# A change to a kernel

A Trainium2 kernel in raw Bass. Each change is traced through the code before it is run; then its result is given, and at the end why.

## The inputs

The reference program's inputs, by name, type and shape:

~~~text
L0_attn_x: float32 [4, 1024, 128]
L0_attn_w_qkv: float32 [128, 16, 192]
L0_attn_w_out: float32 [16, 64, 128]
L0_ffn_attention_mask: float32 [4, 1, 512, 512]
L0_ffn_position_ids: int32 [4, 512]
L0_ffn_router_w: float32 [128, 1]
L0_ffn_router_b: float32 [1]
L0_ffn_wq: float32 [128, 128]
L0_ffn_wk: float32 [128, 128]
L0_ffn_wv: float32 [128, 128]
L0_ffn_wo: float32 [128, 128]
L0_ffn_w1: float32 [128, 512]
L0_ffn_w2: float32 [512, 128]
L0_ffn_ln1: float32 [128]
L0_ffn_ln2: float32 [128]
L0_c: float32 [4, 128]
L0_wmod: float32 [128, 768]
L1_attn_Wq: float32 [128, 128]
L1_attn_bq: float32 [128]
L1_attn_Wk: float32 [128, 128]
L1_attn_bk: float32 [128]
L1_attn_Wv: float32 [128, 128]
L1_attn_bv: float32 [128]
L1_attn_Wo: float32 [128, 128]
L1_attn_bo: float32 [128]
L1_ffn_router_w: float32 [8, 128]
L1_ffn_expert_weights: float32 [8, 128, 128]
L1_c: float32 [4, 128]
L1_wmod: float32 [128, 768]
~~~

## The kernel

This version passes the check below. Parts that the changes do not touch are left out, as marked.

~~~python
from contextlib import ExitStack
import numpy as np
import concourse.bass as bass
from concourse import mybir
from concourse.alu_op_type import AluOpType as ALU
ACT = mybir.ActivationFunctionType
AX = mybir.AxisListType.X
F32 = mybir.dt.float32
BF16 = mybir.dt.bfloat16
I32 = mybir.dt.int32
P = 128
D = 128
B = 4
S = 1024
T = S // P
HALF = S // 2
# ... lines 17 to 26 left out
E = 8
# ... lines 28 to 38 left out
NP = H // 2
# ... lines 40 to 65 left out
UNITS = NG * C
UI = 32
NI1 = UNITS * UI
US = UI // 2
STEPS1 = UNITS * US
LEAD = 24
# ... lines 72 to 90 left out
def uses_of_pairs1(b):
    order = []
    for k in range(-LEAD, STEPS1):
        if k + LEAD < STEPS1:
            order.append(("max", k + LEAD))
        if k + LEAD in ROWS_AT:
            order.append(("row", ROWS_AT[k + LEAD]))
        if k in CTX_AT:
            order.append(("ctx", CTX_AT[k]))
        if k in OUT_AT and b + 1 < B:
            order.append(("out", OUT_AT[k]))
        for step in LATE_STEPS[b].get(k, ()) if b in LATE_STEPS else ():
            if step[0][0] != "~":
# ... lines 104 to 110 stand in the diff
            "o_s", "o_sT", "wo0", "~h2", "hn2", "w1f", "w2f", "sct0", "sct1"]
PREP = ["~lnc_a", "~lnc_b", "lnc0", "lnc1", "pj0", "pj1", "rt0", "rt1", "pj2", "pj3", "rt2", "rt3", "v1_0", "v1_1", "~split"]
VALUES1 = ["v1_0", "v1_1"]
LNA = ["~lna_a", "~lna_b", "lna0", "lna1"]
NSLOT = NP * NI
def prep_of(b):
    return PREP if b < B - 1 else ["~" + s if s in VALUES1 else s for s in PREP]
# ... lines 118 to 135 stand in the diff
    first, last = (12, 82) if a == 1 else (1, 82)
    for n, step in enumerate(steps):
        slots[first + n * (last - first) // len(steps)].append(step)
# ... lines 139 to 144 left out
    if a >= 2:
        slots[0].insert(0, ("ctx7", a - 2))
    for c in range(C):
# ... lines 148 to 155 stand in the diff
        if step[0][0] != "~":
            k = first + n * (last - first) // banked
            n += 1
            at.setdefault(k, []).append(step)
# ... lines 160 to 166 stand in the diff
def side_order():
    order = chain_of(-1)
    for a in range(B):
        for steps in SLOT_STEPS[a]:
# ... lines 171 to 177 stand in the diff
def shape_constants():
# ... lines 179 to 219 left out
def adaln_kernel(nc, i, out):
# ... lines 221 to 224 left out
    with ExitStack() as ctx:
# ... lines 226 to 237 left out
        ones_bf = sb("ones_bf", [P, P], BF16)
# ... lines 239 to 261 left out
        experts = stage[:, S:2 * S].rearrange("p (e d) -> p e d", e=E)
        xs3 = [sb(f"x_b{n}", [P, T, D]) for n in range(3)]
        h_room = sb("h", [P, T, D + 2])
        h, extra = h_room[:, :, 0:D], h_room[:, :, D:D + 2]
        hTs = [sb(f"hT{n}", [P, S]) for n in range(2)]
        mod0 = [sb(f"mod0{n}", [P, 4, D]) for n in range(2)]
        mod1 = sb("mod1", [P, 2, D])
# ... lines 269 to 279 left out
        q_bf = sb("q_bf", [P, S], BF16)
# ... lines 281 to 360 left out
        lg = sb("lg", [P, T, E])
# ... lines 362 to 367 left out
        coef = sb("coef", [P, T, E])
# ... lines 369 to 371 left out
        banks = [ctx.enter_context(nc.psum_tensor(f"banks{n}", [P, 2, HALF], F32)) for n in range(4)]
        bank = [banks[n // 2][:, n % 2, :] for n in range(8)]
# ... lines 374 to 396 left out
        def sem(name):
            return sems[name]
        def filled(eng, step):
            side.of(step)
            eng.wait_ge(sem("side_mm"), SIDE[step] + 1)
        def read_out(eng, step):
            eng.wait_ge(sem("side_out"), SIDE[step] + 1)
        def stacks_loaded(eng, count):
            for g in range(NG):
                eng.wait_ge(sem(f"stacks{g}"), 16 * LOADS1 * count)
# ... lines 407 to 413 left out
        def _(sp):
# ... lines 415 to 417 left out
            def load_x(b):
                sp.dma_start(xs3[b % 3][:, :, :], i["L0_attn_x"][b, :, :].rearrange("(t p) d -> p t d", p=P)).then_inc(sem(f"x_in{b % 3}"), 16)
            w_pairs = i["L0_attn_w_qkv"].rearrange("e (p h) n -> p e h n", h=2)
            def load_weights(n):
                if n:
                    sp.wait_ge(sem("qk_proj"), 4 * n)
                    sp.wait_ge(sem("v_proj"), 2 * n)
                for k in range(2):
                    sp.dma_start(w_qk[k][:, :].rearrange("e (h d) -> e h d", h=2), w_pairs[n % NP, :, :, k * HD0:(k + 1) * HD0]).then_inc(sem("w_pair"), 16)
                sp.dma_start(w_v[:, :].rearrange("e (h d) -> e h d", h=2), w_pairs[n % NP, :, :, 2 * HD0:]).then_inc(sem("w_pair"), 16)
# ... lines 428 to 465 left out
            def inverses_load(n):
# ... lines 467 to 469 left out
                if n >= 2 * NP and n % NP == 0:
                    filled(sp, ("ctx7", n // NP - 2))
                rows = inv_dram[n].rearrange("(s c) m -> s (c m)", c=C)
                for s in range(2):
                    sp.dma_start(inv_bc[s * HD0:(s + 1) * HD0, :], rows[s:s + 1, :].broadcast_to([HD0, S])).then_inc(sem("inv_loaded"), 16)
            def tables_free(b):
# ... lines 476 to 484 stand in the diff
                    sp.wait_ge(sem("x_final"), T // 2 * m + r + 1)
                    sp.dma_start(out[m, 2 * r * P:2 * (r + 1) * P, :].rearrange("(k p) d -> p k d", p=P), xs3[m % 3][:, 2 * r:2 * r + 2, :]).then_inc(sem("stored"), 16)
                yield MOE[-1]
            def mod_side(b):
                tables_free(b)
                if b:
                    for part in "ml":
                        sp.wait_ge(sem("scratch_k" + part), 16 * b)
                sp.dma_start(mask_in, i["L0_ffn_attention_mask"][b, 0, :, :].rearrange("(c p) n -> p c n", p=P)).then_inc(sem("mask_in"), 16)
                sp.dma_start(w1, i["L0_ffn_w1"]).then_inc(sem("w_ffn"), 16)
                sp.dma_start(w2, i["L0_ffn_w2"].rearrange("(c p) n -> p c n", p=P)).then_inc(sem("w_ffn"), 16)
# ... lines 496 to 503 stand in the diff
                n = "qk".index(a)
                sp.wait_ge(sem("split_" + part), 4 * b + 2 * n + 2)
                if b:
                    stacks_loaded(sp, b)
                sp.dma_start(scratch[a][part], split[a][part]).then_inc(sem(f"scratch_{a}{part}"), 16)
            def prep_side(b):
                for s in prep_of(b):
                    if s[-4:] == "v1_0":
                        split_out(b, "q", "h")
                    if s == "~split":
                        for a, part in ("qm", "ql", "kh", "km", "kl"):
                            split_out(b, a, part)
                    yield s
            def stack_group(b, g):
# ... lines 518 to 530 left out
                for a, dst in (("k", ks[g]), ("q", qs[g])):
                    for part in "hml":
                        sp.wait_ge(sem(f"scratch_{a}{part}"), 16 * (b + 1))
                        for row, *parts in TERMS:
                            if parts["qk".index(a)] == part:
                                src = scratch[a][part].rearrange("(g a d) t -> a d g t", a=2, d=HD)
# ... lines 537 to 544 left out
            def lna_side(b):
                if b >= 3:
                    sp.wait_ge(sem("stored"), 64 * (b - 2))
                    load_x(b)
                for s in LNA:
# ... lines 550 to 568 stand in the diff
                    n = NP * a + p
                    for k in range(NI):
# ... lines 571 to 580 left out
                        if k == 6 and n + 2 < PAIRS and (p + 1 < NP or a == 0):
                            load_weights(n + 2)
                        if a and p == NP - 1 and k == 1:
                            stack_group(a - 1, 0)
                        for s, of in SLOT_STEPS[a][p * NI + k]:
                            if s not in ("den", "ctx7") and s[:2] != "op":
                                assert next(steps) == s
                assert next(steps, None) is None
# ... lines 589 to 594 stand in the diff
                    inverses_store(last)
                    inverses_load(last)
                    for g in (2, 3):
# ... lines 598 to 605 stand in the diff
                sp.dma_start(ones_bf_dram[:, g, :], k_bf[0:2, :]).then_inc(sem("setup_ones"), 16)
# ... lines 607 to 622 stand in the diff
        def _(pool):
# ... lines 624 to 630 left out
            pool.memset(q_bf[0:K_ALL - K_ST, :], 0.0).then_inc(sem("setup_ones"), 1)
            for count, (ap, value) in enumerate(fills):
                set_once(count, ap, value)
            def cast_queries(n):
# ... lines 635 to 637 left out
                for c in range(C):
                    cols = slice(c * HALF, (c + 1) * HALF)
# ... lines 640 to 642 left out
                    pool.tensor_copy(q_bf[:, cols], qT[q][:, cols]).then_inc(sem("qb_cast"), 1)
# ... lines 644 to 651 left out
            def add_up(n, m):
                c, j, lo = EXP_ITEMS[m]
                if j:
# ... lines 655 to 660 left out
                    pool.tensor_tensor(sv, sv, ring0[SLOT[m]][:, :, 0:HALF - lo], ALU.add).then_inc(sem("added"), 1)
# ... lines 662 to 689 left out
        def _(pe):
            def mm(dst, lhsT, rhs, start=True, stop=True):
                return pe.matmul(dst, lhsT, rhs, start=start, stop=stop)
# ... lines 693 to 706 left out
            def project(n, k):
                hT = hTs[n // NP % 2]
                if k == 0:
                    pe.wait_ge(sem("w_pair"), 48 * (n + 1))
                for c in range(C):
# ... lines 712 to 715 left out
                    mm(bank[6 + c][:, :], w_qk[k][:, :], hT[:, c * HALF:(c + 1) * HALF]).then_inc(sem("qk_proj"), 1)
            def project_v(n):
                hT = hTs[n // NP % 2]
# ... lines 719 to 813 left out
            def mod0_side(b):
# ... lines 815 to 821 stand in the diff
                    transposes((f"ctxT{c}", m), ctx1s[m], "ctx1", (UNITS - 1) * (m + 1), c)
                    yield f"ctxT{c}"
                for c in range(C):
                    side_free((f"wo1_{c}", m))
                    for t in range(4 * c, 4 * c + 4):
# ... lines 827 to 832 stand in the diff
                    transposes((f"lnd{c}", m), h, "ln_d_h", T * m + 4 * (c + 1), c)
                    yield f"lnd{c}"
                side_free(("lg", m))
                for t in range(T):
                    last = mm(side[:, t * E:(t + 1) * E], hT[:, t * P:(t + 1) * P], router1[:, :])
                last.then_inc(sem("side_mm"), 1)
                yield "lg"
                for s in ("~lg", "~best1", "~best2", "~coef"):
                    yield s
                pe.wait_ge(sem("w_moe"), 16 * min(m + 1, B - 1))
                for n in range(2 * T):
                    t, a = divmod(n, 2)
                    side_free((f"ex{n}", m))
                    mm(side[:, :], hT[:, t * P:(t + 1) * P], experts[:, 4 * a:4 * a + 4, :].rearrange("p e d -> p (e d)")).then_inc(sem("side_mm"), 1)
                    yield f"ex{n}"
                yield "~moe"
            def mod_side(b, hT):
# ... lines 850 to 854 left out
                for c in range(C):
                    side_free((f"w{c}", b))
                    mm(side[:, :], router0_rep[:, :], hT[:, c * HALF:(c + 1) * HALF]).then_inc(sem("side_mm"), 1)
# ... lines 858 to 980 left out
            def prep_side(b, hT):
                yield "~lnc_a"
                yield "~lnc_b"
                for c in range(C):
                    transposes((f"lnc{c}", b), h, "ln_c_h", T * b + 4 * (c + 1), c)
                    yield f"lnc{c}"
                def project1(k):
                    n, c = divmod(k, C)
                    side_free((f"pj{k}", b))
                    mm(side[:, :], attn_w[:, n, :], hT[:, c * HALF:(c + 1) * HALF]).then_inc(sem("side_mm"), 1)
                    return f"pj{k}"
                def rotate1(k):
                    n, c = divmod(k, C)
                    side_free((f"rt{k}", b))
                    mm(side[:, :], const("rot1"), qk_f[:, n, c * HALF:(c + 1) * HALF]).then_inc(sem("side_mm"), 1)
                    return f"rt{k}"
                for n in range(2):
                    for k in range(2):
                        yield project1(2 * n + k)
                    for k in range(2):
                        yield rotate1(2 * n + k)
                if b < B - 1:
                    yield from values_side(b, hT)
                else:
                    yield "~v1_0"
                    yield "~v1_1"
                yield "~split"
            def values_side(b, hT):
                for c in range(C):
                    side_free((f"v1_{c}", b))
                    for t in range(4 * c, 4 * c + 4):
                        last = mm(side[:, (t % 4) * P:(t % 4 + 1) * P], hT[:, t * P:(t + 1) * P], attn_w[:, 2, :])
                    last.then_inc(sem("side_mm"), 1)
                    yield f"v1_{c}"
            def lna_side(b):
                yield "~lna_a"
                yield "~lna_b"
                for c in range(C):
                    transposes((f"lna{c}", b), h, "ln_a_h", T * b + 4 * (c + 1), c)
                    yield f"lna{c}"
# ... lines 1021 to 1038 stand in the diff
                elif step[0][:2] == "op":
                    project_out(step)
                elif step[0] == "ctx7":
# ... lines 1042 to 1044 left out
            def pair_free1(b, what, of):
                n = USE1[b][what, of]
                if n < 2:
                    pe.wait_ge(sem("row_max"), NI * min(PAIRS, NP * (b + 2)))
                    pe.wait_ge(sem("mrow_evac"), 2 * min(PAIRS, NP * (b + 2)))
                    if b:
                        pe.wait_ge(sem("row_max1"), STEPS1 * b)
                        pe.wait_ge(sem("ctx1"), (UNITS - 1) * b)
                else:
                    used, by = USES1[b][n - 2]
                    if used == "max":
                        pe.wait_ge(sem("row_max1"), STEPS1 * b + by + 1)
# ... lines 1057 to 1084 left out
            def st1_item(b, n):
# ... lines 1086 to 1101 left out
                mm(bank[ST1_BANK[n % 3]][:, :], ks[u // C][rows, a // 2, j * P:(j + 1) * P], qs[u // C][rows, a // 2, (u % C) * HALF:(u % C + 1) * HALF]).then_inc(sem("st1_mm"), 1)
# ... lines 1103 to 1148 left out
            def first_pair(n, k):
                if k < 2:
                    if k == 0 and n:
                        pe.wait_ge(sem("row_max1"), STEPS1 * (n // NP - 1))
# ... lines 1153 to 1163 left out
            def pair(n, nxt, steps, lead):
                a, p = divmod(n, NP)
                for m in range(NI):
# ... lines 1167 to 1178 left out
                    if nxt:
                        for k in NEXT_MAX_AT.get(m, ())[1:]:
                            max_item(n + 1, k)
                        if m in PROJECT_AT:
                            if p == NP - 1 and m == min(PROJECT_AT):
                                read_out(pe, ("lna1", a + 1))
# ... lines 1185 to 1190 left out
                        side_step(steps, step)
# ... lines 1192 to 1203 stand in the diff
            for a in range(B):
                steps = chain(a)
                for p in range(NP):
# ... lines 1207 to 1213 stand in the diff
                            first_pair(NP * (a + 1), k - FIRST_PAIR_AT)
                    pv1_items(a - 1, STEPS1 // 2 - 1)
# ... lines 1216 to 1227 stand in the diff
            act.activation(c_den[:, :, :], c_raw[:, :, :], ACT.Exp, scale=-1.0).then_inc(sem("setup_c_exp"), 1)
# ... lines 1229 to 1232 left out
            def queries(n):
                for c in range(C):
                    act.wait_ge(sem("qk_proj"), 4 * n + c + 1)
                    copy(qT[n % 2][:, c * HALF:(c + 1) * HALF], bank[6 + c][:, :]).then_inc(sem("q_evac"), 1)
            def values(n):
                for c in range(C):
                    act.wait_ge(sem("v_proj"), 2 * n + c + 1)
                    copy(v0[n % 2][:, 4 * c:4 * c + 4, :], bank[6 + c][:, :].rearrange("p (t d) -> p t d", t=4)).then_inc(sem("v_evac"), 1)
            def max_rows(n, c):
                act.wait_ge(sem("mrow_mm"), 2 * n + c + 1)
                copy(m_row[n % 2][:, c * HALF:(c + 1) * HALF], bank[ROW_BANK[c]][:, :]).then_inc(sem("mrow_evac"), 1)
# ... lines 1244 to 1248 left out
            def exp_item(n, m):
# ... lines 1250 to 1258 left out
                else:
# ... lines 1260 to 1263 left out
                    dst = ring0[SLOT[m]][:, :, 0:HALF - lo]
                act.activation(dst, banks[1][:, :, lo:HALF], ACT.Exp, scale=SCALE0).then_inc(sem("expd"), 1)
            def turned(step, hT, l, b, c, shift, scale1):
                filled(act, step)
                act.activation(hT[:, c * HALF:(c + 1) * HALF], side[:, :], ACT.Identity,
                               bias=mod_col[:, l, shift, b:b + 1], scale=mod_col[:, l, scale1, b:b + 1]).then_inc(sem("side_out"), 1)
            def mod0_side(b):
                filled(act, ("mod0", b))
# ... lines 1272 to 1279 stand in the diff
                yield "mod1"
                for c in range(C):
# ... lines 1282 to 1289 stand in the diff
                yield "lg"
                act.wait_ge(sem("lg_sub"), m + 1)
                act.activation(lg[:, :, :], lg[:, :, :], ACT.Exp).then_inc(sem("lg_exp"), 1)
# ... lines 1293 to 1299 stand in the diff
                        act.wait_ge(sem("moe"), T * m + t - 3)
                    filled(act, (f"ex{n}", m))
                    for e in range(4 * a, 4 * a + 4):
                        bias = bias_tok[:, t:t + 1] if e == 0 else 0.0
                        ins = act.activation(prod[:, t % 4, e, :], side[:, (e % 4) * D:(e % 4 + 1) * D], ACT.Identity, bias=bias, scale=coef[:, t, e:e + 1])
                    ins.then_inc(sem("side_out"), 1)
                    yield f"ex{n}"
                yield "~moe"
            def mod_side(b, hT):
                yield "~lnb_a"
                yield "~lnb_b"
# ... lines 1311 to 1318 stand in the diff
                    yield f"w{c}"
                for s in MOD_ATTN[MOD_ATTN.index("~wcol"):MOD_ATTN.index("pickT0")]:
                    yield s
                for c in range(C):
                    filled(act, (f"pickT{c}", b))
                    copy(pickT[:, c * HALF:(c + 1) * HALF], side[:, :]).then_inc(sem("side_out"), 1)
# ... lines 1325 to 1377 left out
            def prep_side(b, hT):
                yield "~lnc_a"
                yield "~lnc_b"
                for c in range(C):
                    turned((f"lnc{c}", b), hT, 1, b, c, 0, 1)
                    yield f"lnc{c}"
                def keep(k):
                    n, c = divmod(k, C)
                    filled(act, (f"pj{k}", b))
                    act.activation(qk_f[:, n, c * HALF:(c + 1) * HALF], side[:, :], ACT.Identity, bias=qk_bias[:, n:n + 1]).then_inc(sem("side_out"), 1)
                def part(k, which):
                    n, c = divmod(k, C)
                    act.wait_ge(sem("rope1" if which == "h" else "rest1"), 4 * b + k + 1)
                    copy(split["qk"[n]][which][:, c * HALF:(c + 1) * HALF], qk_f[:, n, c * HALF:(c + 1) * HALF]).then_inc(sem("split_" + which), 1)
                if b:
                    stacks_loaded(act, b)
                for k in range(2):
                    keep(k)
                    yield f"pj{k}"
                yield "rt0"
                part(0, "h")
                yield "rt1"
                keep(2)
                part(1, "h")
                part(0, "m")
                yield "pj2"
                keep(3)
                part(1, "m")
                yield "pj3"
                yield "rt2"
                part(2, "h")
                yield "rt3"
                part(3, "h")
                part(2, "m")
                yield "v1_0" if b < B - 1 else "~v1_0"
                part(3, "m")
                yield "v1_1" if b < B - 1 else "~v1_1"
                yield "~split"
            def lna_side(b, hT):
                yield "~lna_a"
                yield "~lna_b"
                for c in range(C):
                    turned((f"lna{c}", b), hT, 0, b, c, 0, 1)
                    yield f"lna{c}"
# ... lines 1422 to 1439 stand in the diff
                elif step[0] == "ctx7" or step[0][:2] == "op":
# ... lines 1441 to 1443 left out
            def max_rows1(b, u):
                act.wait_ge(sem("mrow1_mm"), UNITS * b + u + 1)
                qs, _ = stacks1(b)
                src = banks[(0, 3)[USE1[b]["row", u] % 2]]
                for par in range(2):
                    r = par * HM + M_ROW
                    copy(qs[u // C][r:r + 2, :, (u % C) * HALF:(u % C + 1) * HALF], src[r:r + 2, :, :]).then_inc(sem("mrow1"), 1)
            def o1_raw(b, u):
# ... lines 1452 to 1456 left out
                elif u == 0:
                    filled(act, ("ctx7", b - 1))
                copy(o_raw[u % C], bank[4][:, :]).then_inc(sem("o1_raw"), 1)
            def step1(b, k, steps=None):
                for n in range(2 * k, 2 * k + 2):
                    if n >= 0:
# ... lines 1463 to 1472 left out
                        act.activation(ring1[n % 8], bank[ST1_BANK[n % 3]][:, :], ACT.Exp, scale=SCALE).then_inc(sem("expd1"), 1)
# ... lines 1474 to 1487 left out
            def pair(n, nxt, steps, lead):
                a, p = divmod(n, NP)
                for m in range(NI):
# ... lines 1491 to 1502 left out
                            side_step(steps, step)
# ... lines 1504 to 1513 stand in the diff
                steps = chain(a)
# ... lines 1515 to 1518 left out
                if a:
# ... lines 1520 to 1526 stand in the diff
                            first_pair(NP * (a + 1), k - FIRST_PAIR_AT)
                    o1_raw(a - 1, UNITS - 1)
                    if a - 1 in LATE_STEPS:
# ... lines 1530 to 1541 stand in the diff
            def link(ins, s="dve_chain"):
# ... lines 1543 to 1549 left out
            dve.memset(ones_bf[:, :], 1.0).then_inc(sem("setup_masks"), 1)
# ... lines 1551 to 1621 left out
            def keys(n):
                for c in range(C):
                    dve.wait_ge(sem("qk_proj"), 4 * n + 2 + c + 1)
                    dve.tensor_copy(kT[n % 2][:, c * HALF:(c + 1) * HALF], bank[6 + c][:, :]).then_inc(sem("k_evac"), 1)
# ... lines 1626 to 1635 left out
            def contexts(n, c):
# ... lines 1637 to 1645 left out
                dve.tensor_copy(oT[n % OSLOTS][:, c * HALF:(c + 1) * HALF], bank[4][:, :]).then_inc(sem("o_out"), 1)
# ... lines 1647 to 1651 left out
            def add_out(step):
# ... lines 1653 to 1656 left out
                residual(xs3[a % 3], c, side[:, :], mod0[a % 2][:, 0, :]).then_inc(sem("side_out"), 1)
            def mod0_side(b):
                yield "mod0"
                read_out(dve, ("mod0", b))
                m = mod0[b % 2]
# ... lines 1662 to 1668 stand in the diff
                gates(mod1, mod1[:, :, :])
                yield "ctxT0"
                yield "ctxT1"
                for c in range(C):
                    filled(dve, (f"wo1_{c}", m))
# ... lines 1674 to 1683 stand in the diff
                yield "lnd0"
                yield "lnd1"
# ... lines 1686 to 1689 left out
                filled(dve, ("lg", m))
                dve.tensor_copy(lg[:, :, :], side[:, 0:T * E].rearrange("p (t e) -> p t e", t=T)).then_inc(sem("side_out"), 1)
                read_out(dve, ("lg", m))
                link(dve.reduce_max(m1[:, :], lg[:, :, :], AX))
                tt(lg[:, :, :], lg[:, :, :], over_e(m1[:, :]), ALU.subtract).then_inc(sem("lg_sub"), 1)
                yield "lg"
                yield "~lg"
# ... lines 1697 to 1703 left out
                link(dve.reduce_sum(m2[:, :], lg[:, :, :], AX))
                link(dve.reciprocal(m2[:, :], m2[:, :]))
                link(tt(lg[:, :, :], lg[:, :, :], over_e(m2[:, :]), ALU.mult))
# ... lines 1707 to 1717 left out
                tt(bias_tok[:, :], nvar[:, :], e1[:, :], ALU.mult).then_inc(sem("coef"), 1)
# ... lines 1719 to 1722 left out
                tt(coef[:, :, :], oh1[:, :, :], oh2[:, :, :], ALU.add).then_inc(sem("coef"), 1)
                yield "~coef"
                def gather_up(t):
                    read_out(dve, (f"ex{2 * t + 1}", m))
                    dve.tensor_reduce(moe[:, t, :], prod[:, t % 4, :, :].rearrange("p e d -> p d e"), AX, ALU.add).then_inc(sem("moe"), 1)
                for n in range(2 * T):
                    if n >= 3 and n % 2 == 1:
                        gather_up(n // 2 - 1)
                    yield f"ex{n}"
                gather_up(T - 1)
                dve.wait_ge(sem("moe"), T * (m + 1))
                for r in range(T // 2):
                    two = slice(2 * r, 2 * r + 2)
                    link(tt(moe[:, two, :], moe[:, two, :], mod1[:, 1, :].unsqueeze(1).to_broadcast([P, 2, D]), ALU.mult))
                    tt(x[:, two, :], x[:, two, :], moe[:, two, :], ALU.add).then_inc(sem("x_final"), 1)
                yield "~moe"
            def mod_side(b):
                x = xs3[b % 3]
                m0 = mod0[b % 2]
# ... lines 1742 to 1749 stand in the diff
                normal(x, 1, "ln_b_h")
# ... lines 1751 to 1762 left out
                dve.wait_ge(sem("w_col"), T * (b + 1))
# ... lines 1764 to 1770 stand in the diff
                    dve.tensor_scalar(larger[t], w_row[:, t * P:], w_col[:, t:t + 1], None, ALU.is_gt, ALU.add, accum_out=cnt[:, t, 0:1]).then_inc(sem("larger"), 1)
# ... lines 1772 to 1897 left out
            def values1(b, c):
                filled(dve, (f"v1_{c}", b))
                tt(v1[:, 4 * c:4 * c + 4, :, 0:HD], side[:, :].rearrange("p (t h d) -> p t h d", t=4, h=H),
                   vo_bias[:, 0, :].rearrange("p (h d) -> p h d", h=H).unsqueeze(1).to_broadcast([P, 4, H, HD]), ALU.add).then_inc(sem("side_out"), 1)
            def prep_side(b):
# ... lines 1903 to 1924 left out
                def rest1(k, part):
# ... lines 1926 to 1928 left out
                    dve.wait_ge(sem("split_" + part), 4 * b + k + 1)
# ... lines 1930 to 1952 left out
                if b < B - 1:
                    values1(b, 1)
# ... lines 1955 to 1959 left out
            def lna_side(b):
                x = xs3[b % 3]
                dve.wait_ge(sem(f"x_in{b % 3}"), 16 * (b // 3 + 1))
                statistics(x)
                yield "~lna_a"
                scales()
                if b >= 2:
                    filled(dve, ("lnc1", b - 2))
                elif b:
                    filled(dve, ("lna1", b - 1))
                normal(x, 0, "ln_a_h")
                yield "~lna_b"
                normal(x, 1, "ln_a_h")
                yield "lna0"
# ... lines 1974 to 1993 stand in the diff
# ... lines 1994 to 1996 left out
            def final_max1(b, u):
                four = slice(4 * (u % C), 4 * (u % C) + 4)
                dve.wait_ge(sem("row_max1"), STEPS1 * b + US * (u + 1))
# ... lines 2000 to 2022 left out
            def add_out1(b, c):
                dve.wait_ge(sem("out_mm"), 2 * b + c + 1)
                residual(xs3[(b + 1) % 3], c, banks[(0, 3)[USE1[b]["out", c] % 2]][:, 0, :], mod0[(b + 1) % 2][:, 0, :]).then_inc(sem("res_a"), 1)
# ... lines 2026 to 2052 left out
            def pair(n, nxt, steps, lead):
                a, p = divmod(n, NP)
                for m in range(NI):
# ... lines 2056 to 2073 left out
                        side_step(steps, step)
# ... lines 2075 to 2084 stand in the diff
                steps = chain(a)
# ... lines 2086 to 2092 stand in the diff
                            invert(NP * (a + 1) - 1)
# ... lines 2094 to 2104 stand in the diff
        "L1_ffn_router_w", "L1_ffn_expert_weights", "L1_c", "L1_wmod"]
def kernel(**inputs):
    import numpy as _np
    import concourse.bacc as _bacc
    from concourse import mybir as _mybir
    from concourse.bass_utils import run_bass_kernel_spmd as _run
# ... lines 2111 to 2120 left out
~~~

## The check

Each version is built for the chip and then run in the instruction-level simulator with its race detector on. The run must end, and the outputs must be finite and agree with the reference within bounds. A version can fail by a data race, a semaphore race, a deadlock, NaN or inf, wrong values, a read of memory that it has not written, or a refusal by the build. The simulator fills memory that was never written with NaN and refuses most reads of bytes that still belong to an earlier tile.

## Change 1, to the kernel above

~~~diff
--- before.py
+++ after.py
@@ -104,7 +104,8 @@
                 order.append(("side", step))
     return order
 MOD0 = ["mod0", "~gates0"]
-MOE = (["mod1", "ctxT0", "ctxT1", "wo1_0", "wo1_1", "~lnd_a", "~lnd_b", "lnd0", "lnd1", "lg", "~lg", "~best1", "~best2", "~coef"]
+ADD1 = ["mod1", "ctxT0", "ctxT1", "wo1_0", "wo1_1"]
+MOE = (["~lnd_a", "~lnd_b", "lnd0", "lnd1", "lg", "~lg", "~best1", "~best2", "~coef"]
        + [f"ex{n}" for n in range(2 * T)] + ["~moe"])
 MOD_ATTN = ["~lnb_a", "~lnb_b", "lnb0", "lnb1", "w0", "w1", "~wcol", "~larger0", "~larger1", "nb", "~sel", "thr", "slots", "~pick", "gather", "idx",
             "pickT0", "pickT1", "maskrows", "hn1", "trig", "qkv", "rot0", "msel", "~kdiag", "sc0", "sc1", "pT0", "sc2", "pT1", "sc3", "pT2", "pT3",
@@ -118,18 +119,22 @@
 def chain_of(a):
     steps = []
     if 2 <= a < B:
-        steps += [(s, a - 2) for s in MOE]
+        steps += [(s, a - 2) for s in ADD1]
     if 0 <= a < B:
         steps += [(s, a) for s in MOD0]
-    if 1 <= a <= B:
-        steps += [(s, a - 1) for s in MOD_ATTN + prep_of(a - 1)]
-    if a == B + 1:
-        steps += [(s, B - 1) for s in VALUES1]
-    if a > B:
-        steps += [(s, a - 3) for s in MOE]
-    if a + 1 < B:
+    if 1 <= a < B:
+        steps += [(s, a - 1) for s in MOD_ATTN + PREP]
+    if a + 1 < B - 1:
         steps += [(s, a + 1) for s in LNA]
     return steps
+def late_chain_of(b):
+    if b == B:
+        return [(s, B - 1) for s in ADD1 + MOE]
+    if b == B - 1:
+        return [(s, b) for s in VALUES1] + [(s, b - 1) for s in ADD1 + MOE]
+    if b == B - 2:
+        return [(s, b - 1) for s in MOE] + [(s, b + 1) for s in MOD_ATTN + prep_of(b + 1)]
+    return [(s, b - 1) for s in MOE] + [(s, b + 2) for s in LNA]
 def slots_of(a):
     steps = chain_of(a)
     slots = [[] for _ in range(NSLOT)]
@@ -148,8 +153,7 @@
         slots[5 * NI + 7 + c].append((f"op0_{c}", a))
     return slots
 SLOT_STEPS = [slots_of(a) for a in range(B)]
-def late_steps_of(a, first, last):
-    steps = chain_of(a)
+def spread(steps, first, last):
     banked = sum(step[0][0] != "~" for step in steps)
     at, n, k = {}, 0, first
     for step in steps:
@@ -160,7 +164,13 @@
         else:
             at.setdefault(k + 1 if n else k, []).append(step)
     return at
-LATE_STEPS = {B - 2: late_steps_of(B, 29, STEPS1 - 1), B - 1: late_steps_of(B + 1, 1 - LEAD, 90)}
+def late_steps_of(b):
+    steps = late_chain_of(b)
+    if b == B - 1:
+        return spread(steps, 1 - LEAD, 90)
+    cut, first, last = (len(MOE), 29, STEPS1 - 1) if b == B - 2 else (len(MOE), 97, 113)
+    return {**spread(steps[:cut], -1, first - 1 if b == B - 2 else 84), **spread(steps[cut:], first, last)}
+LATE_STEPS = {b: late_steps_of(b) for b in range(1, B)}
 USES1 = [uses_of_pairs1(b) for b in range(B)]
 USE1 = [{use: n for n, use in enumerate(order)} for order in USES1]
 LATE_IN = {step: b for b in LATE_STEPS for steps in LATE_STEPS[b].values() for step in steps if step[0][0] != "~"}
@@ -171,7 +181,9 @@
             order += steps
         if a:
             order.append(("den", NP * a + NP - 1))
-    order += chain_of(B) + [("ctx7", B - 2)] + chain_of(B + 1) + [("ctx7", B - 1)] + chain_of(B + 2)
+        if 1 < a:
+            order += late_chain_of(a - 1)
+    order += [("ctx7", B - 2)] + late_chain_of(B - 1) + [("ctx7", B - 1)] + late_chain_of(B)
     return [step for step in order if step[0][0] != "~"]
 SIDE = {step: n for n, step in enumerate(side_order())}
 assert len(SIDE) == len(side_order())
@@ -476,9 +488,6 @@
                 if b:
                     sp.wait_ge(sem("rope1"), 4 * b)
             def moe_side(m):
-                if m < B - 1:
-                    tables_free(m + 1 if m < B - 2 else B)
-                    sp.dma_start(experts, i["L1_ffn_expert_weights"].rearrange("e h o -> h e o")).then_inc(sem("w_moe"), 16)
                 for s in MOE[:-1]:
                     yield s
                 for r in range(T // 2):
@@ -496,8 +505,8 @@
                 for s in MOD_ATTN:
                     if s == "sct0":
                         filled(sp, ("w2f", b))
-                        if b >= 1:
-                            filled(sp, (f"ex{2 * T - 1}", min(b - 1, B - 3)))
+                        if b >= 2:
+                            filled(sp, (f"ex{2 * T - 1}", b - 2))
                         sp.dma_start(stage[:, :], rope_dram[:]).then_inc(sem("w_rope"), 16)
                     yield s
             def split_out(b, a, part):
@@ -550,19 +559,26 @@
                     yield s
             def chain(a):
                 if 2 <= a < B:
-                    yield from moe_side(a - 2)
+                    yield from ADD1
                 if 0 <= a < B:
                     for s in MOD0:
                         yield s
-                if 1 <= a <= B:
+                if 1 <= a < B:
                     yield from mod_side(a - 1)
                     yield from prep_side(a - 1)
-                if a == B + 1:
+                if a + 1 < B - 1:
+                    yield from lna_side(a + 1)
+            def late_chain(b):
+                if b == B - 1:
                     yield from VALUES1
-                if a > B:
-                    yield from moe_side(a - 3)
-                if a + 1 < B:
-                    yield from lna_side(a + 1)
+                if b >= B - 1:
+                    yield from ADD1
+                yield from moe_side(b - 1)
+                if b == B - 2:
+                    yield from mod_side(B - 1)
+                    yield from prep_side(B - 1)
+                if b < B - 2:
+                    yield from lna_side(b + 2)
             def first_attention(a):
                 steps = chain(a)
                 for p in range(NP):
@@ -589,6 +605,9 @@
             def second_attention(b):
                 last = NP * (b + 2) - 1
                 if b < B - 1:
+                    if b:
+                        tables_free(b + 1)
+                        sp.dma_start(experts, i["L1_ffn_expert_weights"].rearrange("e h o -> h e o")).then_inc(sem("w_moe"), 16)
                     sums_store(last)
                     stack_group(b, 1)
                     sums_load(last)
@@ -598,8 +617,8 @@
                         stack_group(b, g)
                     if b + 2 < B:
                         load_weights(last + 2)
-            def straight(a):
-                for _ in chain(a):
+            def straight(steps):
+                for _ in steps:
                     pass
             sp.wait_ge(sem("setup_ones"), 2)
             for g in range(2):
@@ -607,16 +626,17 @@
                 sp.dma_start(zeros_bf_dram[:, g, :], q_bf[0:K_ALL - K_ST, :]).then_inc(sem("setup_ones"), 16)
             sp.wait_ge(sem("setup_ones"), SETUP_ROWS)
             load_weights(1)
-            straight(-1)
+            straight(chain(-1))
             for a in range(B):
                 first_attention(a)
                 if a:
                     second_attention(a - 1)
-            straight(B)
+                if a >= 2:
+                    straight(late_chain(a - 1))
             for g in range(NG):
                 stack_group(B - 1, g)
-            straight(B + 1)
-            straight(B + 2)
+            straight(late_chain(B - 1))
+            straight(late_chain(B))
             sp.wait_ge(sem("stored"), 64 * B)
         N_SETUP_LOADS = 16 * len(SETUP_LOADS)
         @block.gpsimd
@@ -815,7 +835,7 @@
                 mod_rows(("mod0", b), 0, b, slice(0, 4))
                 yield "mod0"
                 yield "~gates0"
-            def moe_side(m, hT):
+            def add1_side(m):
                 mod_rows(("mod1", m), 1, m, slice(4, 6))
                 yield "mod1"
                 for c in range(C):
@@ -827,6 +847,7 @@
                         last = mm(side[:, (t % 4) * P:(t % 4 + 1) * P], ctxT[:, t * P:(t + 1) * P], attn_w[:, 3, :])
                     last.then_inc(sem("side_mm"), 1)
                     yield f"wo1_{c}"
+            def moe_side(m, hT):
                 yield "~lnd_a"
                 yield "~lnd_b"
                 for c in range(C):
@@ -1021,18 +1042,25 @@
             def chain(a):
                 hT = hTs[(a + 1) % 2]
                 if 2 <= a < B:
-                    yield from moe_side(a - 2, hT)
+                    yield from add1_side(a - 2)
                 if 0 <= a < B:
                     yield from mod0_side(a)
-                if 1 <= a <= B:
+                if 1 <= a < B:
                     yield from mod_side(a - 1, hT)
                     yield from prep_side(a - 1, hT)
-                if a == B + 1:
-                    yield from values_side(B - 1, hTs[a % 2])
-                if a > B:
-                    yield from moe_side(a - 3, hT)
-                if a + 1 < B:
+                if a + 1 < B - 1:
                     yield from lna_side(a + 1)
+            def late_chain(b):
+                if b == B - 1:
+                    yield from values_side(b, hTs[b % 2])
+                if b >= B - 1:
+                    yield from add1_side(b - 1)
+                yield from moe_side(b - 1, hTs[(b - 1) % 2])
+                if b == B - 2:
+                    yield from mod_side(B - 1, hTs[(B - 1) % 2])
+                    yield from prep_side(B - 1, hTs[(B - 1) % 2])
+                if b < B - 2:
+                    yield from lna_side(b + 2)
             def side_step(steps, step):
                 if step[0] == "den":
                     sums(step[1])
@@ -1192,12 +1220,11 @@
                     if lead:
                         for k in B_LEAD.get(m, ()):
                             step1(a - 1, k)
-            def straight(a):
-                for _ in chain(a):
-                    if a > B:
-                        for _ in range(3):
-                            mm(bank[6][:, :], ones_bf[:, :], q_bf[:, 0:HALF])
-            straight(-1)
+            def straight(steps, filler=False):
+                for _ in steps:
+                    for _ in range(3 if filler else 0):
+                        mm(bank[6][:, :], ones_bf[:, :], q_bf[:, 0:HALF])
+            straight(chain(-1))
             for k in range(FIRST_STEPS):
                 first_pair(0, k)
             st_item(0, 0)
@@ -1207,7 +1234,7 @@
                     pair(NP * a + p, p + 1 < NP or a == 0, steps, p == NP - 1 and a > 0)
                 if a:
                     sums(NP * (a + 1) - 1)
-                    steps = chain(B)
+                    steps = late_chain(a - 1) if a >= 2 else None
                     for k in range(-1, STEPS1):
                         step1(a - 1, k, steps)
                         if a + 1 < B and k >= FIRST_PAIR_AT:
@@ -1216,12 +1243,12 @@
                     if a + 1 < B:
                         st_item(NP * (a + 1), 0)
             ctx_last(B - 2)
-            steps = chain(B + 1)
+            steps = late_chain(B - 1)
             for k in range(-LEAD, STEPS1):
                 step1(B - 1, k, steps)
             pv1_items(B - 1, STEPS1 // 2 - 1)
             ctx_last(B - 1)
-            straight(B + 2)
+            straight(late_chain(B), filler=True)
         @block.scalar
         def _(act):
             act.wait_ge(sem("setup_loads"), N_SETUP_LOADS)
@@ -1272,8 +1299,8 @@
                 copy(mod0[b % 2][:, :, :].rearrange("p a d -> p (a d)"), side[:, :]).then_inc(sem("side_out"), 1)
                 yield "mod0"
                 yield "~gates0"
-            def moe_side(m, hT):
-                if m == B - 1:
+            def add1_side(m):
+                if m:
                     act.wait_ge(sem("x_final"), T // 2 * m)
                 filled(act, ("mod1", m))
                 copy(mod1[:, :, :].rearrange("p a d -> p (a d)"), side[:, 0:2 * D]).then_inc(sem("side_out"), 1)
@@ -1282,8 +1309,11 @@
                     filled(act, (f"ctxT{c}", m))
                     copy(ctxT[:, c * HALF:(c + 1) * HALF], side[:, :]).then_inc(sem("side_out"), 1)
                     yield f"ctxT{c}"
-                for s in ("wo1_0", "wo1_1", "~lnd_a", "~lnd_b"):
-                    yield s
+                yield "wo1_0"
+                yield "wo1_1"
+            def moe_side(m, hT):
+                yield "~lnd_a"
+                yield "~lnd_b"
                 for c in range(C):
                     turned((f"lnd{c}", m), hT, 1, m, c, 3, 4)
                     yield f"lnd{c}"
@@ -1293,7 +1323,8 @@
                 for s in ("~lg", "~best1", "~best2", "~coef"):
                     yield s
                 act.wait_ge(sem("coef"), 2 * (m + 1))
-                stacks_loaded(act, m + 1 if m < B - 2 else B)
+                for part in ("qh", "qm", "ql", "kh"):
+                    act.wait_ge(sem("scratch_" + part), 16 * min(m + 2, B))
                 for n in range(2 * T):
                     t, a = divmod(n, 2)
                     if t >= 4:
@@ -1311,8 +1342,8 @@
                 for c in range(C):
                     turned((f"lnb{c}", b), hT, 0, b, c, 3, 4)
                     yield f"lnb{c}"
-                if b:
-                    act.wait_ge(sem("x_final"), T // 2 * min(b, B - 2))
+                if b >= 2:
+                    act.wait_ge(sem("x_final"), T // 2 * (b - 1))
                 for c in range(C):
                     filled(act, (f"w{c}", b))
                     act.activation(w_row[:, c * HALF:(c + 1) * HALF], side[:, :], ACT.Identity, bias=router0_b[:, 0:1]).then_inc(sem("side_out"), 1)
@@ -1422,18 +1453,25 @@
             def chain(a):
                 hT = hTs[(a + 1) % 2]
                 if 2 <= a < B:
-                    yield from moe_side(a - 2, hT)
+                    yield from add1_side(a - 2)
                 if 0 <= a < B:
                     yield from mod0_side(a)
-                if 1 <= a <= B:
+                if 1 <= a < B:
                     yield from mod_side(a - 1, hT)
                     yield from prep_side(a - 1, hT)
-                if a == B + 1:
+                if a + 1 < B - 1:
+                    yield from lna_side(a + 1, hT)
+            def late_chain(b):
+                if b == B - 1:
                     yield from VALUES1
-                if a > B:
-                    yield from moe_side(a - 3, hT)
-                if a + 1 < B:
-                    yield from lna_side(a + 1, hT)
+                if b >= B - 1:
+                    yield from add1_side(b - 1)
+                yield from moe_side(b - 1, hTs[(b - 1) % 2])
+                if b == B - 2:
+                    yield from mod_side(B - 1, hTs[(B - 1) % 2])
+                    yield from prep_side(B - 1, hTs[(B - 1) % 2])
+                if b < B - 2:
+                    yield from lna_side(b + 2, hTs[b % 2])
             def side_step(steps, step):
                 if step[0] == "den":
                     sums_out(step[1])
@@ -1504,10 +1542,10 @@
                     if lead:
                         for k in B_LEAD.get(m - 1, ()):
                             step1(a - 1, k)
-            def straight(a):
-                for _ in chain(a):
+            def straight(steps):
+                for _ in steps:
                     pass
-            straight(-1)
+            straight(chain(-1))
             for k in range(FIRST_STEPS):
                 first_pair(0, k)
             for a in range(B):
@@ -1520,7 +1558,7 @@
                     for k in B_LEAD[NI - 1]:
                         step1(a - 1, k)
                     sums_out(NP * (a + 1) - 1)
-                    steps = chain(B)
+                    steps = late_chain(a - 1) if a >= 2 else None
                     for k in range(-1, STEPS1):
                         step1(a - 1, k, steps)
                         if a + 1 < B and k >= FIRST_PAIR_AT:
@@ -1530,12 +1568,12 @@
                         for step in LATE_STEPS[a - 1].get(STEPS1 - 1, ()):
                             side_step(steps, step)
                         assert next(steps, None) is None
-            steps = chain(B + 1)
+            steps = late_chain(B - 1)
             for k in range(-LEAD, STEPS1):
                 step1(B - 1, k, steps)
             assert next(steps, None) is None
             o1_raw(B - 1, UNITS - 1)
-            straight(B + 2)
+            straight(late_chain(B))
         @block.vector
         def _(dve):
             links = {}
@@ -1662,7 +1700,7 @@
                 gates(m, m[:, 0::3, :])
                 dve.tensor_scalar(m[:, 2, :], m[:, 2, :], 1.0, None, ALU.add).then_inc(sem("gates0"), 1)
                 yield "~gates0"
-            def moe_side(m):
+            def add1_side(m):
                 x = xs3[m % 3]
                 yield "mod1"
                 read_out(dve, ("mod1", m))
@@ -1674,10 +1712,12 @@
                     residual(x, c, side[:, :], mod1[:, 0, :], bias=vo_bias[:, 1, :]).then_inc(sem("side_out"), 1)
                     read_out(dve, (f"wo1_{c}", m))
                     yield f"wo1_{c}"
+            def moe_side(m):
+                x = xs3[m % 3]
                 statistics(x)
                 yield "~lnd_a"
                 scales()
-                filled(dve, ("lna1", m + 2) if m + 2 < B else ("lnc1", B - 1))
+                filled(dve, ("lnc1", min(m + 1, B - 1)))
                 normal(x, 0, "ln_d_h")
                 yield "~lnd_b"
                 normal(x, 1, "ln_d_h")
@@ -1742,8 +1782,8 @@
                 statistics(x)
                 yield "~lnb_a"
                 scales()
-                if b >= 1:
-                    filled(dve, ("lnd1", min(b - 1, B - 3)))
+                if b >= 2:
+                    filled(dve, ("lnd1", b - 2))
                 filled(dve, ("lna1", b + 1 if b + 1 < B else b))
                 normal(x, 0, "ln_b_h")
                 yield "~lnb_b"
@@ -1764,7 +1804,7 @@
                 link(dve.tensor_copy(extra[:, :, 0], w_col[:, :]))
                 link(dve.tensor_copy(extra[:, :, 1], const("row")))
                 yield "~wcol"
-                if b == B - 1:
+                if b:
                     for part in ("qh", "qm", "ql", "kh"):
                         dve.wait_ge(sem("scratch_" + part), 16 * b)
                 for t in range(T):
@@ -1974,20 +2014,27 @@
                 yield "lna1"
             def chain(a):
                 if 2 <= a < B:
-                    yield from moe_side(a - 2)
+                    yield from add1_side(a - 2)
                 if 0 <= a < B:
                     yield from mod0_side(a)
-                if 1 <= a <= B:
+                if 1 <= a < B:
                     yield from mod_side(a - 1)
                     yield from prep_side(a - 1)
-                if a == B + 1:
+                if a + 1 < B - 1:
+                    yield from lna_side(a + 1)
+            def late_chain(b):
+                if b == B - 1:
                     for c in range(C):
-                        values1(B - 1, c)
+                        values1(b, c)
                         yield f"v1_{c}"
-                if a > B:
-                    yield from moe_side(a - 3)
-                if a + 1 < B:
-                    yield from lna_side(a + 1)
+                if b >= B - 1:
+                    yield from add1_side(b - 1)
+                yield from moe_side(b - 1)
+                if b == B - 2:
+                    yield from mod_side(B - 1)
+                    yield from prep_side(B - 1)
+                if b < B - 2:
+                    yield from lna_side(b + 2)
             def row_max1(b, m):
                 u, t, g, c = max_item1(m)
                 dve.wait_ge(sem("s1_mm"), STEPS1 * b + m + 1)
@@ -2075,10 +2122,10 @@
                     if lead:
                         for k in B_LEAD.get(m, ()):
                             step1(a - 1, k)
-            def straight(a):
-                for _ in chain(a):
+            def straight(steps):
+                for _ in steps:
                     pass
-            straight(-1)
+            straight(chain(-1))
             for k in range(FIRST_STEPS):
                 first_pair(0, k)
             for a in range(B):
@@ -2086,7 +2133,7 @@
                 for p in range(NP):
                     pair(NP * a + p, p + 1 < NP or a == 0, steps, p == NP - 1 and a > 0)
                 if a:
-                    steps = chain(B)
+                    steps = late_chain(a - 1) if a >= 2 else None
                     for k in range(-1, STEPS1):
                         step1(a - 1, k, steps)
                         if k == 4:
@@ -2094,11 +2141,11 @@
                         if a + 1 < B and k >= FIRST_PAIR_AT:
                             first_pair(NP * (a + 1), k - FIRST_PAIR_AT)
             ctx_last(B - 2)
-            steps = chain(B + 1)
+            steps = late_chain(B - 1)
             for k in range(-LEAD, STEPS1):
                 step1(B - 1, k, steps)
             ctx_last(B - 1)
-            straight(B + 2)
+            straight(late_chain(B))
 _INS = ["L0_attn_x", "L0_attn_w_qkv", "L0_attn_w_out", "L0_ffn_attention_mask", "L0_ffn_position_ids", "L0_ffn_router_w", "L0_ffn_router_b",
         "L0_ffn_wq", "L0_ffn_wk", "L0_ffn_wv", "L0_ffn_wo", "L0_ffn_w1", "L0_ffn_w2", "L0_ffn_ln1", "L0_ffn_ln2", "L0_c", "L0_wmod",
         "L1_attn_Wq", "L1_attn_bq", "L1_attn_Wk", "L1_attn_bk", "L1_attn_Wv", "L1_attn_bv", "L1_attn_Wo", "L1_attn_bo",
~~~

### Trace

1. The hunks, in order.
 - Step lists: MOE splits into ADD1 and MOE; `chain_of` loses some work to `late_chain_of`, spread over second attentions b=1,2,3; `side_order` follows.
 - SP: `moe_side` loses its `tables_free` and the `experts` load (`w_moe`); the `sct0` wait moves to `b - 2`; new `late_chain`; `second_attention` gains the `experts` load under `if b:`; the tail calls change.
 - PE: `moe_side` splits; `late_chain` picks `hTs`; the filler becomes a flag.
 - ACT: waits on `x_final` and `scratch_*` replace older ones.
 - DVE: `filled` guards before `normal`, the `scratch_*` wait and the chains change.

2. Are the lists and the engine generators in the same order? With B=4: chain(-1) is LNA 0; chain(0) is MOD0 0 and LNA 1; chain(1) is MOD0 1, mod 0, prep 0, LNA 2; chain(2) is ADD1 0, MOD0 2, mod 1, prep 1; chain(3) is ADD1 1, MOD0 3, mod 2, prep 2. late(1) is MOE 0, LNA 3; late(2) is MOE 1, mod 3, prep 3; late(3) is VALUES1 3, ADD1 2, MOE 2; late(4) is ADD1 3, MOE 3. The printed generators on SP, PE, ACT and DVE yield exactly these.

3. Do the merged dicts of `spread` collide? MOE has 19 banked steps. For b=1, `spread(steps[:cut], -1, 84)` puts the last one at -1+18*85//19=79 and `~moe` at 80; LNA sits at 97 and 105. For b=2 the last is at -1+18*29//19=26 and `~moe` at 27, below 29. No key is overwritten.

4. Are `hTs` safe? late(1): MOE 0 writes `hTs[0]`, whose last readers are the a=2 projections, earlier in PE order; the PE's `side_mm` increment that `turned` awaits comes after them, and the skill's TensorE page has matmuls start and complete in program order. LNA 3 goes to `hTs[b % 2]`=`hTs[1]`, matching `hTs[n // NP % 2]` for a=3. late(2) uses `hTs[1]` for MOE 1 and then mod 3. Closed.

5. Is `h` overwritten early? MOE 0 awaits `("lnc1", min(m + 1, B - 1))`=lnc1 of 1, the latest transpose. LNA 3 only names `("lnc1", b - 2)`, but the DVE has already passed `filled(dve, ("lg", m))`, which on the monotone `side_mm` implies lnd1 of 0. mod 2 awaits lnd1 of 0 and lna1 of 3. Closed.

6. Are `mod1` and the split/prod buffers safe? ADD1 1 writes `mod1` after `x_final` >= 4, the end of MOE 0. mod 2 awaits `x_final` >= 4 and mod 3 awaits 8, so the previous MOE has finished before their overwrites. How `prod` overlaps the split buffers is in left-out lines; the new ACT wait of 16*min(m+2,4) covers the stores of qh, qm, ql and kh.

7. How does x of batch 3 reach LNA 3? DVE: `dve.wait_ge(sem(f"x_in{b % 3}"), 16 * (b // 3 + 1))` needs x_in0 >= 32, and the second increment comes only from `load_x(3)`. SP issues that in `lna_side(3)`, now inside `late_chain(1)`, which runs by `if a >= 2: straight(late_chain(a - 1))` after `second_attention(1)` has returned.

8. Can `second_attention(1)` return? It has last=3*NP-1 and ends with `if b + 2 < B: load_weights(last + 2)`, so n=3*NP+1. `load_weights` first does `sp.wait_ge(sem("qk_proj"), 4 * n)`: 4*(3*NP+1), that is, pairs 0 to 3*NP all projected. Each pair gives 4 increments (k=0,1 and c=0,1). Pair 3*NP is the first of a=3.

9. Who projects pair 3*NP? At a=2 the last `pair` has `nxt` = (p+1<NP or a==0) = False, so it falls to `first_pair(NP * (a + 1), k - FIRST_PAIR_AT)` in the loop where late(1) runs. It must use `hTs[1]` holding LNA 3. PE reaches lna0 at k=97, whose transposes await `ln_a_h` from the DVE, which awaits x_in0 >= 32, which SP has not issued. SP awaits `qk_proj` of that pair. This is a cycle: SP -> PE -> DVE -> SP. Before the change LNA 3 belonged to chain(2), whose SP load came inside `first_attention(2)`, ahead of this wait.

10. Could pair 3*NP be projected before k=97? The value of FIRST_PAIR_AT and part of `first_pair` stand in left-out lines. A projection that early would take stale `hTs[1]`, so the intended order gives the cycle. The remaining question is whether another stop exists independent of this.

11. Count `w_moe`. PE waits `16 * min(m + 1, B - 1)`: 16, 32, 48, 48 for m=0..3; that line is untouched. The removed code loaded for m=0,1,2, giving 48. The new load is under `if b < B - 1:` and `if b:` in `second_attention`, called for b=0,1,2, hence only b=1 and b=2: 32. Between the a-loop and `straight(late_chain(B - 1))` SP issues only `stack_group(B - 1, g)`. No printed line gives a third load, and an earlier unseen one would have contradicted the old counts.

12. Consequence: at MOE 2 in late(3) PE waits for 48 with at most 32 ever arriving, so it stops for ever. The bytes agree: mod 3 in late(2) puts the rope table into `stage[:, :]`, covering `experts`, so a reload was needed.

13. Weighing: the buffer hand-offs traced in steps 4 to 6 close, apart from the unseen `prod` overlap. Two stalls remain. The x load of batch 3 behind `load_weights(3*NP+1)` would be met first, in second attention 1; the missing third `w_moe` increment is certain from printed counts and would stop MOE 2 even if the first did not. Forecast: a deadlock.

Verdict before the run: it deadlocks (chance of passing: 3 in 100).

### Result

The version deadlocked.

~~~text
DeadlockException: Deadlock detected!
simulate(): machine quiescent with 35 timeline(s) still parked — deadlock:
  core 0 I-12739: parked on SemWait { wait: SyncWait { sync_type: semaphore, id: 142, ant_name: Some("ln_a_h"), wait_mode: sem_ge_imm, wait_value: Some(28), wait_reg: None }, receive_overhead_ns: 29 }
  core 0 I-22307: parked on SemWait { wait: SyncWait { sync_type: semaphore, id: 108, ant_name: Some("side_mm"), wait_mode: sem_ge_imm, wait_value: Some(157), wait_reg: None }, receive_overhead_ns: 8 }
  core 0 I-2511: parked on SemWait { wait: SyncWait { sync_type: semaphore, id: 119, ant_name: Some("q_evac"), wait_mode: sem_ge_imm, wait_value: Some(49), wait_reg: None }, receive_overhead_ns: 35 }
[cut]
~~~

## Trying a fix

Steps 7 to 9 found this cycle: `ln_a_h` at 28 is T*3+4, the first half of LNA 3, and `q_evac` at 49 fits pair 24. The list is cut before SP. Steps 11 and 12 add `w_moe`. Repair both: load pair 25 after `late_chain(1)`, and load `experts` a third time.

~~~diff
--- before.py
+++ after.py
@@ -616,6 +616,4 @@
                     for g in (2, 3):
                         stack_group(b, g)
-                    if b + 2 < B:
-                        load_weights(last + 2)
             def straight(steps):
                 for _ in steps:
@@ -634,6 +632,10 @@
                 if a >= 2:
                     straight(late_chain(a - 1))
+                if a and a + 1 < B:
+                    load_weights(NP * (a + 1) + 1)
             for g in range(NG):
                 stack_group(B - 1, g)
+            tables_free(B)
+            sp.dma_start(experts, i["L1_ffn_expert_weights"].rearrange("e h o -> h e o")).then_inc(sem("w_moe"), 16)
             straight(late_chain(B - 1))
             straight(late_chain(B))
~~~

SP now stores batch 0 and loads batch 3 before it waits for the projection of pair 24, so LNA 3 can feed that projection. The third `experts` load waits for `rope1` at 16 and brings `w_moe` to 48, after MOE 1 and the rope table of batch 3. The main risk is a buffer overlap in left-out lines, such as `prod` against the split buffers. Chance of passing: 72 in 100.

The patched version passed the check.

The run confirms that the patch cures both stalls: the version ends and passes, though it was not run on a chip. The two moves were tested together, so neither is proven alone. The change stays whole. In SP's stream the weights of pair `NP * (a + 1) + 1` for `a` = 2 now stand behind `late_chain(1)`. The third `experts` load stands behind the stack groups of batch 3, as the load for m=2 did before the change. "pair 24" and "pair 25" guess at `H`, in a left-out line.

## Why change 1 failed

The deciding rule comes from the code: SP runs its stream in order, so it cannot reach `load_x` past a wait that needs the result of that load. Before the change LNA 3 stood in chain(2), which put the load inside `first_attention(2)`, and `moe_side` itself issued the `experts` load for m=0, 1 and 2.

A chip would hang too, since the Trainium skill's hang-debugging page lists unsatisfiable semaphore waits among the causes of hangs.

The trace in hindsight. The forecast of a deadlock was right. Steps 7 to 9 decided it and hold. Step 10 rested on left-out lines (FIRST_PAIR_AT, part of `first_pair`); the message bears out that the transposes of lna0 were reached and stuck.

Steps 11 and 12 recount correctly, but the first run stopped before that fault, and the patched version supplies the third load, so no run showed it. Step 6 left the overlap of `prod` open; the patched version passed with the new waits, and its run reported no race there.

To carry over. When work moves between phases of a kernel with separate engine streams, check on the issuing engine that each moved load still precedes any wait whose increment depends on that load. When a load moves out of a per-batch generator, count its calls again against the largest value awaited.
